# A change to a kernel

A Trainium2 kernel in raw Bass. Each change is traced through the code before it is run; then its result is given, and at the end why.

## The inputs

The reference program's inputs, by name, type and shape:

~~~text
x: float32 [4, 512, 512]
fside_BxS2xS2_0: float32 [4, 512, 512]
ctx_1024: float32 [4, 512, 256]
L0_attn_in_proj_weight: float32 [2048, 512]
L0_attn_conv1d_weight: float32 [1024, 1, 4]
L0_attn_x_proj_weight: float32 [160, 1024]
L0_attn_dt_proj_weight: float32 [1024, 128]
L0_attn_dt_proj_bias: float32 [1024]
L0_attn_A_log: float32 [1024, 16]
L0_attn_D: float32 [1024]
L0_attn_out_proj_weight: float32 [512, 1024]
L0_ffn_gate_w: float32 [16, 512]
L0_ffn_w1: float32 [16, 128, 512]
L0_ffn_w2: float32 [16, 512, 128]
L0_ffn_w3: float32 [16, 128, 512]
L0_ffn_ws_gate: float32 [512, 512]
L0_ffn_ws_up: float32 [512, 512]
L0_ffn_ws_down: float32 [512, 512]
L0_ffn_shared_gate_w: float32 [1, 512]
~~~

## The kernel

This version passes the check below. Parts that the changes do not touch are left out, as marked.

~~~python
from contextlib import ExitStack
import numpy as np
import concourse.bass as bass
from concourse import mybir
F32 = mybir.dt.float32
BF16 = mybir.dt.bfloat16
U32 = mybir.dt.uint32
ALU = mybir.AluOpType
ACT = mybir.ActivationFunctionType
AX = mybir.AxisListType
P = 128
B = 4
T = 512
D = 512
# ... lines 15 to 21 left out
TT = T // P
KD = D // P
NBLK = DI // P
# ... lines 25 to 41 left out
for _b in range(B + 1):
    if _b > 0:
        W_SEQ += [("o", _b - 1, _k) for _k in range(NBLK - 1)]
    if _b < B:
# ... lines 46 to 48 left out
    if _b < B:
# ... lines 50 to 61 left out
PAIR_BEHIND = 3
Y_BEHIND = 5
# ... lines 64 to 83 stand in the diff
          exp_w, out):
    with ExitStack() as ctx:
        def sb(name, shape, dt=F32):
            return ctx.enter_context(nc.sbuf_tensor(name, shape, dt))
        def sem(name):
            return ctx.enter_context(nc.semaphore(name))
        bc_dram = nc.dram_tensor("bc_dram", (2 * NS, T), F32, kind="Internal").ap()
# ... lines 91 to 94 left out
        ones = sb("ones", [P, P])
# ... lines 96 to 102 left out
        dtb = sb("dtb", [P, NBLK])
# ... lines 104 to 111 left out
        x3T = sb("x3T", [P, KD, T])
        delta = sb("delta", [P, NBLK, T])
        u = sb("u", [P, NBLK, T])
        zg = sb("zg", [P, NBLK, T])
        BB = sb("BB", [P, NS, T])
        CB = sb("CB", [P, NS, T])
        du = sb("du", [P, 2, T])
        work = sb("work", [P, 6144])
        pairs = sb("pairs", [P, 4, T])
        etm = sb("etm", [P, 2, T + TAPS - 1])
        xn = sb("xn", [P, TT, D])
        xT = sb("xT", [P, KD, T])
        hm = sb("hm", [P, 2, T])
# ... lines 125 to 130 stand in the diff
        tw = sb("tw", [P, 2, TT])
        sg = sb("sg", [P, TT])
# ... lines 133 to 135 left out
        dBu = work[:, 2048:6144].rearrange("p (s n t) -> p s n t", s=CHUNK_SLOTS, n=2)
        late_pairs = work[:, 0:2048].rearrange("p (s t) -> p s t", s=4)
        prod = [pairs[:, i, :] for i in range(4)] + [late_pairs[:, i, :] for i in range(4)]
# ... lines 139 to 152 left out
        th = etf[:, 0:T].rearrange("p (s t) -> p s t", s=2)
        eT = etf[:, T:2 * T].rearrange("p (s t) -> p s t", s=2)
# ... lines 155 to 169 left out
        base = xT[:, 2, 64:128].rearrange("p (t e) -> p t e", t=TT)
        ranks = xT[:, 2, 128:256].rearrange("p (i t e) -> p i t e", i=2, t=TT)
# ... lines 172 to 180 stand in the diff
        down_ps = [bank[0], bank[3]]
        def gu_bank(v):
            return bank[1 + v % 2] if v < SHARED else bank[2 - (v - SHARED) % 2]
        def rows_bank(r):
            return bank[1] if r < 2 else bank[0]
        def width(v):
            return TH if v < SHARED else P
        R = bank[4:7]
        Y = bank[7]
        S = {n: sem(n) for n in (
# ... lines 191 to 197 stand in the diff
            "x_res o_used xw_in var_ready rstd_ready xn_ready tr_done xc_ps s_arg s_pow diag_ready sbc_ps "
            "rinv_ready wdiag_ready mg_ready wsc_ps wsc_ready q_ready qT_ps qT_ready lin_ps h_ready hth_ready "
            "a_ready x3_ready lg_ps ex_arg ex_ready "
            "linkA linkAN linkLN linkX linkG linkO linkS").split()}
# ... lines 202 to 225 left out
        def _(sp):
            def batch_x(b):
                return x[b].rearrange("(t p) d -> p t d", p=P)
            def load_x(b):
                if b >= 2:
                    sp.wait_ge(S["scattered"], 16 * 2 * TT * (b - 1))
                else:
                    wait(sp, "a_tr_done", TT * b)
                sp.dma_start(xn[:], batch_x(b)).then_inc(S["x_in"], 16)
# ... lines 235 to 305 left out
            def load_experts(be):
                for w in range(SHARED):
                    if w + UP_RING < SHARED:
                        load_up(be, w + UP_RING)
                    if w + DOWN_RING < SHARED:
# ... lines 311 to 319 stand in the diff
                        load_rows(be, j)
                    if 0 <= j - 6 < ROUTED:
# ... lines 322 to 324 left out
            load_x(0)
            weights("xi", 0, 0, W_RING)
            for dst, src in ((cw, conv_w), (dtb, dt_b), (dsk, d_skip), (A_sb, a_log), (xpw, xp_w),
                             (dtw, dt_w), (gatew, gate_w)):
                sp.dma_start(dst[:], src).then_inc(S["const_in"], 16)
            for b in range(B):
# ... lines 331 to 363 left out
            load_experts(B - 1)
            sp.wait_ge(S["out_done"], 16 * B)
        @block.gpsimd
        def _(pool):
            nc.gpsimd.memset(ident[:], 0.0).then_inc(S["zero_done"], 1)
            nc.gpsimd.memset(ones[:], 1.0)
# ... lines 370 to 380 left out
            nc.gpsimd.affine_select(out=earlier[:], in_=ones[:], compare_op=ALU.is_gt, fill=0.0, base=0,
# ... lines 382 to 386 left out
            def head(a):
                power("a_var_ready", a + 1, rstd[:], mv[:, :, 1], halfpow[:, 1, :], "a_rstd_ready")
            def norm(l):
                power("var_ready", l + 1, rstd[:], mv[:, :, 1], halfpow[:, 1, :], "rstd_ready")
            def smooth(m, layer):
# ... lines 392 to 404 stand in the diff
                    smooth(m, 0)
                    smooth(m, 1)
                if a is not None:
                    for i in range(NBLK // 2):
                        softplus(a, i)
                if m is not None:
                    norm(2 * m + 1)
                if a is not None:
                    for i in range(NBLK // 2, NBLK):
                        softplus(a, i)
            def scan_stage(b, scan, experts):
                def du_block(j):
                    pool.wait_ge(S["delta_ready"], NBLK * b + j + 1)
                    pool.wait_ge(S["u_ready"], NBLK * b + j + 1)
                    wait(pool, "dbu_ready", PAIRS * b + NS // 2 * (j - 1))
                    nc.gpsimd.tensor_tensor(du[:, j % 2, :], delta[:, j, :], u[:, j, :], ALU.mult
                                            ).then_inc(S["du_ready"], 1)
                def chunk(k):
                    j, n0 = k // (NS // 2), 2 * (k % (NS // 2))
# ... lines 424 to 429 stand in the diff
                def pair(m):
                    lo, hi = prod[2 * (m % PAIR_SLOTS)], prod[2 * (m % PAIR_SLOTS) + 1]
                    pool.wait_ge(S["prod_done"], UNITS * b + 2 * m + 2)
                    nc.gpsimd.tensor_tensor(lo, lo, hi, ALU.add).then_inc(S["pair_ready"], 1)
                def scatter(i, t):
                    be = b - 1
                    if i == 0 and t == 0:
                        pool.wait_ge(S["route_done"], 2 * (be + 1))
                        pool.wait_ge(S["xn_ready"], TT * 2 * (be + 1))
                        if be == 0:
                            pool.wait_ge(S["xs_zeroed"], 16 * ROUTED)
                        else:
                            for s in range(2):
                                pool.wait_ge(xs_in[s], 16 * ring_uses(be, s))
                    nc.gpsimd.indirect_dma_start(xs_dram[:, :], bass.IndirectOffsetOnAxis(ap=posi[:, i, t:t + 1], axis=0),
                                                 xn[:, t, :], None).then_inc(S["scattered"], 16)
                def gather(i, t):
                    be = b - 1
                    if i == 0 and t == 0:
                        for s in range(2):
                            pool.wait_ge(ys_out[s], 16 * ring_uses(be + 1, s))
                        pool.wait_ge(S["gu_done"], VISITS * (be + 1))
                        pool.wait_ge(S["down_done"], VISITS * (be + 1))
                        pool.wait_ge(S["rows_ps"], ROUTED * (be + 1))
                    nc.gpsimd.indirect_dma_start(back[1 - i][t], None, ys_dram[:, :],
                                                 bass.IndirectOffsetOnAxis(ap=posi[:, i, t:t + 1], axis=0)
                                                 ).then_inc(S["ys_back"], 16)
                for k in range(PAIRS + TAIL):
                    if scan and k < PAIRS:
# ... lines 459 to 461 left out
                            du_block(k // (NS // 2) + 1)
                        chunk(k)
# ... lines 464 to 476 stand in the diff
            for b in range(B):
                phase1(b, b - 1 if b > 0 else None)
                scan_stage(b, True, b > 0)
            phase1(None, B - 1)
            scan_stage(B, False, True)
        @block.scalar
        def _(sc):
            def head(a, t):
                sc.wait_ge(S["a_tr_done"], TT * a + t + 1)
                if a > 1 and t == 0:
                    sc.wait_ge(S["gu_done"], VISITS * (a - 1))
                    for s in range(2):
# ... lines 489 to 494 stand in the diff
                if m < 2:
                    wait(sc, "down_done", VISITS * (a - 1))
                else:
                    sc.wait_ge(S["conv_done"], NBLK * a + m - 1)
                wait(sc, "y_done", NBLK * (a - 1) + m + 1)
                nc.scalar.copy(etm[:, m % 2, TAPS - 1:TAPS - 1 + T], ps[:, :])
                nc.scalar.activation(u[:, m, :], ps[:, :], ACT.Identity, scale=cw[:, m, TAPS - 1:TAPS]
                                     ).then_inc(S["xpad_ready"], 1)
            def silu_x(a, m):
                sc.wait_ge(S["conv_done"], NBLK * a + m + 1)
                nc.scalar.activation(u[:, m, :], u[:, m, :], ACT.Silu).then_inc(S["u_ready"], 1)
            def z(a, m):
                sc.wait_ge(S["z_ps"], NBLK * a + m + 1)
                nc.scalar.activation(zg[:, m, :], bank[6 + m % 2][:, :], ACT.Silu).then_inc(S["z_ready"], 1)
            def bc_dt(a):
                sc.wait_ge(S["bc_ps"], a + 1)
                nc.scalar.copy(bcS, bank[4][0:2 * NS, :]).then_inc(S["bc_ready"], 1)
# ... lines 512 to 543 stand in the diff
                             ew_up.rearrange("p s d -> p (s d)").rearrange("p (t d) -> p t d", t=TT)
                             ).then_inc(S["out_done"], 16)
            def scan_stage(b, scan, experts):
                def decay(c):
                    j, n, q = c // NS, c % NS, UNITS * b + c
                    if n == 0:
                        sc.wait_ge(S["delta_ready"], NBLK * b + j + 1)
                    wait(sc, "prod_done", q - RING + 1)
                    nc.scalar.activation(R[q % RING][:, :], delta[:, j, :], ACT.Exp, scale=A_sb[:, j, n:n + 1]
                                         ).then_inc(S["da_ready"], 1)
                def x3(i):
                    if i == 0:
                        sc.wait_ge(S["tr_done"], 2 * b)
                    nc.scalar.copy(x3T[:, i, :], acc[i][:, :]).then_inc(S["x3_ready"], 1)
                def router():
                    sc.wait_ge(S["ex_arg"], b)
                    nc.scalar.activation(pr[:, 0, :, :], pr[:, 0, :, :], ACT.Exp)
                    nc.scalar.activation(gm[:, 3, :], lg[:, :, NE], ACT.Exp, scale=-1.0).then_inc(S["ex_ready"], 1)
                def rows(r):
                    n = ROUTED * (b - 1) + r
                    sc.wait_ge(S["rows_ps"], n + 1)
                    if r >= 2:
                        sc.wait_ge(S["gu_done"], VISITS * (b - 1) + SHARED + r - 1)
                    nc.scalar.copy(xT[:, n % 2, :], rows_bank(r)[:, :]).then_inc(S["rows_ready"], 1)
                def tanh_g(v):
                    q, n = VISITS * (b - 1) + v, width(v)
                    sc.wait_ge(S["gu_done"], q + 1)
                    wait(sc, "t1_done", q - 1)
                    nc.scalar.activation(th[:, v % 2, 0:n], gu_bank(v)[:, 0:n], ACT.Tanh, scale=0.5
                                         ).then_inc(S["eth_ready"], 1)
                def y_rows(r):
                    n = ROUTED * (b - 1) + r
                    sc.wait_ge(S["down_done"], VISITS * (b - 1) + SHARED + r + 1)
                    if r >= 2:
                        sc.wait_ge(ys_out[n % 2], 16 * (ring_uses(b - 1, n % 2) + r // 2))
                    else:
                        sc.wait_ge(S["route_done"], 2 * b)
                    nc.scalar.copy(ys[n % 2], down_ps[1][:, :]).then_inc(S["y_ready"], 1)
                if scan:
                    decay(0)
                    decay(1)
                for p in range(UNITS + TAIL):
                    if scan and p + 2 < UNITS:
                        decay(p + 2)
                    if experts:
# ... lines 589 to 591 left out
                        if p == ROUTE_EXP_AT:
# ... lines 593 to 596 left out
                        for r in range(ROUTED):
                            if VISIT_AT[SHARED + r] - ROWS_COPY_BEFORE == p:
# ... lines 599 to 604 stand in the diff
                for t in range(TT):
                    i = TT * side + t
                    nc.scalar.activation(src[:, t, :], src[:, t, :], ACT.Identity, scale=rr[:, 2, i:i + 1],
                                         bias=magic[:, 0:1]).then_inc(S["mg_ready"], 1)
            def weight_scales(m, layer):
                sc.wait_ge(S["wsc_ps"], 2 * m + layer + 1)
                nc.scalar.copy(wsc, acc[2][:, :]).then_inc(S["wsc_ready"], 1)
            def gates(m):
                for t in range(TT):
                    sc.wait_ge(S["h_ready"], TT * m + t + 1)
                    nc.scalar.activation(hth[:, t, :], x1n[:, t, 0:INT], ACT.Silu).then_inc(S["hth_ready"], 1)
# ... lines 616 to 621 stand in the diff
                        nc.scalar.activation(A_sb[:], A_sb[:], ACT.Exp).then_inc(S["a_exp"], 1)
                    xi(a, 0)
# ... lines 624 to 626 left out
                    silu_x(a, 1)
                    for i in range(3, NBLK - 1):
# ... lines 629 to 635 stand in the diff
                    weight_scales(m, 0)
# ... lines 637 to 663 stand in the diff
                if b > 0:
                    store(b - 1)
            phase1(None, B - 1)
            scan_stage(B, False, True)
            store(B - 1)
        @block.vector
        def _(ve):
# ... lines 671 to 673 left out
            def norm_stats(l, src, st, mv, var_ready, link):
# ... lines 675 to 678 left out
                for t in range(TT):
                    link.mark(V.bn_aggr(mv[:, t, :], st[:, t, :]))
                link.wait()
                V.tensor_scalar(mv[:, :, 1], mv[:, :, 1], EPS_LN, None, ALU.add).then_inc(S[var_ready], 1)
                assert link.n == LINKS["LN"], ("LN", link.n)
            def norm_apply(l, src, dst, mv, rstd, var_ready, rstd_ready, xn_ready):
                ve.wait_ge(S[rstd_ready], l + 1)
                ve.wait_ge(S[var_ready], l + 1)
                for t in range(TT):
                    V.tensor_scalar(dst[:, t, :], src[:, t, :], mv[:, t, 0:1], rstd[:, t:t + 1],
                                    ALU.subtract, ALU.mult).then_inc(S[xn_ready], 1)
# ... lines 690 to 697 stand in the diff
                if m == 0:
                    link(V.memset(etm[:, :, 0:TAPS - 1], 0.0))
                ve.wait_ge(S["xpad_ready"], NBLK * a + m + 1)
                for j in range(TAPS - 1):
                    ins = V.scalar_tensor_tensor(out=u[:, m, :], in0=xp[:, j:j + T], scalar=cw[:, m, j:j + 1],
                                                 in1=u[:, m, :], op0=ALU.mult, op1=ALU.add)
# ... lines 704 to 716 stand in the diff
                    ve.wait_ge(S["da_ready"], q + 1)
                    ve.wait_ge(S["dbu_ready"], PAIRS * b + c // 2 + 1)
                    V.tensor_tensor_scan(R[q % RING][:, :], R[q % RING][:, :], dBu[:, c // 2 % CHUNK_SLOTS, c % 2, :],
                                         0.0, ALU.mult, ALU.add).then_inc(S["scan_done"], 1)
                def product(c):
# ... lines 722 to 725 left out
                    V.tensor_tensor(prod[c % (2 * PAIR_SLOTS)], R[q % RING][:, :], CB[:, n, :], ALU.mult
                                    ).then_inc(S["prod_done"], 1)
                def gated(j):
                    ve.wait_ge(S["nsum_done"], PAIRS * b + NS // 2 * (j + 1))
                    V.scalar_tensor_tensor(out=Y[:, :], in0=u[:, j, :], scalar=dsk[:, j:j + 1], in1=Y[:, :],
                                           op0=ALU.mult, op1=ALU.add).then_inc(S["linkS"], 1)
                    ve.wait_ge(S["linkS"], NBLK * b + j + 1)
                    V.tensor_tensor(zg[:, j, :], Y[:, :], zg[:, j, :], ALU.mult).then_inc(S["y_done"], 1)
                def expert_gate(v):
# ... lines 735 to 737 left out
                    V.scalar_tensor_tensor(out=eT[:, v % 2, 0:n], in0=th[:, v % 2, 0:n], scalar=1.0,
                                           in1=gu_bank(v)[:, 0:n], op0=ALU.add, op1=ALU.mult
                                           ).then_inc(S["t1_done"], 1)
                def expert_up(v):
                    q, n = VISITS * (b - 1) + v, width(v)
                    ve.wait_ge(S["t1_done"], q + 1)
                    V.tensor_tensor(eT[:, v % 2, 0:n], eT[:, v % 2, 0:n], gu_bank(v)[:, n:2 * n], ALU.mult
                                    ).then_inc(S["t2_done"], 1)
                def finish_shared(half):
                    ve.wait_ge(S["down_done"], VISITS * (b - 1) + NSH * (half + 1))
                    for i in range(TT // 2):
                        t = half * TT // 2 + i
                        V.scalar_tensor_tensor(out=x2[:, t, :], in0=down_ps[i][:, :], scalar=sg[:, t:t + 1],
                                               in1=x2[:, t, :], op0=ALU.mult, op1=ALU.add).then_inc(S["shared_done"], 1)
                def combine(i):
# ... lines 753 to 755 left out
                    for t in range(TT):
# ... lines 757 to 760 left out
                        V.scalar_tensor_tensor(out=back[1 - i][t], in0=back[1 - i][t], scalar=tw[:, i, t:t + 1],
                                               in1=x2[:, t, :] if i == 0 else back[1][t],
                                               op0=ALU.mult, op1=ALU.add).then_inc(S["mix_done"], 1)
                link = Chain(ve, "linkG", LINKS["G"] * (b - 1)) if experts else None
                for p in range(UNITS + TAIL):
                    if scan and p < UNITS:
                        scan_unit(p)
                    if scan and 1 <= p <= UNITS:
                        product(p - 1)
                    if scan and p >= NS + Y_BEHIND and p % NS == Y_BEHIND:
                        gated(p // NS - 1)
# ... lines 772 to 781 stand in the diff
                            if VISIT_AT[v] + T2_BEHIND == p:
                                expert_up(v)
# ... lines 784 to 789 left out
                    if scan and b + 1 < B:
# ... lines 791 to 797 stand in the diff
                def __init__(self, b, layer):
# ... lines 799 to 803 left out
                def link(self, first):
                    done = COLUMN_LINKS + (sum(QUANT_LINKS[0]) if self.layer else 0) + sum(QUANT_LINKS[self.layer][:first])
                    return Chain(ve, "linkX", (COLUMN_LINKS + sum(map(sum, QUANT_LINKS))) * self.b + done)
                def reduce(self):
# ... lines 808 to 817 left out
                    V.tensor_tensor(col[:, 3, 0:kt], col[:, 0, 0:kt], col[:, self.inv, 0:kt], ALU.mult
# ... lines 819 to 830 left out
                def scales(self):
                    link = self.link(2)
                    for side, (src, row) in enumerate(((self.x, acc[1]), (self.w, acc[0]))):
# ... lines 834 to 844 left out
                        V.reciprocal(rr[:, 2, r0:r0 + TT], rr[:, 1, r0:r0 + TT]).then_inc(S["rinv_ready"], 1)
# ... lines 846 to 849 left out
                def integers(self):
                    for i in range(2 * TT):
                        ve.wait_ge(S["mg_ready"], 2 * TT * self.r + i + 1)
                        src, o = (self.x if i < TT else self.w)[:, i % TT, :], (i % TT) * self.width
                        V.tensor_scalar(q_rows[i // TT][:, o:o + self.width], src, MAGIC, QMAX,
                                        ALU.subtract, ALU.min).then_inc(S["q_ready"], 1)
# ... lines 856 to 862 left out
                def scaled(self, t, ready):
                    ve.wait_ge(S["lin_ps"], TT * self.r + t + 1)
                    V.scalar_tensor_tensor(out=x1n[:, t, :], in0=acc[t][:, :], scalar=rr[:, 1, t:t + 1], in1=wsc,
                                           op0=ALU.mult, op1=ALU.mult).then_inc(S[ready], 1)
            def residual(b):
# ... lines 868 to 870 left out
                for t in range(TT):
                    V.tensor_tensor(x2[:, t, :], x1n[:, t, :], acc[t][:, :], ALU.add).then_inc(S["linkO"], 1)
# ... lines 873 to 885 left out
            def gated_rows(m):
                for t in range(TT):
                    ve.wait_ge(S["hth_ready"], TT * m + t + 1)
                    V.tensor_tensor(act[:, t, :], hth[:, t, :], x1n[:, t, INT:D], ALU.mult).then_inc(S["a_ready"], 1)
            def second_residual(m, q):
# ... lines 891 to 893 left out
                for t in range(TT):
                    ve.wait_ge(S["linkO"], link_o + TT + t + 1)
                    V.tensor_tensor(x2[:, t, :], x2[:, t, :], x1n[:, t, :], ALU.add).then_inc(S["linkO"], 1)
# ... lines 897 to 899 left out
            def rows_norm(m, l):
                if l % 2 == 1:
                    ve.wait_ge(S["a_tr_done"], TT * min(l // 2 + 2, B))
                norm_apply(l, x2, xn if l % 2 else x1n, mv, rstd, "var_ready", "rstd_ready", "xn_ready")
            def phase1(a, m):
# ... lines 905 to 935 left out
                if m is not None:
                    q0.transposed()
                    ve.wait_ge(S["wsc_ready"], q0.r + 1)
                    for t in range(TT):
                        q0.scaled(t, "h_ready")
                    gated_rows(m)
# ... lines 942 to 971 stand in the diff
            def logits(b, link):
                ve.wait_ge(S["lg_ps"], b + 1)
                link(V.tensor_copy(lg, bank[0][:, 0:TT * (NE + 1)].rearrange("p (t e) -> p t e", t=TT)))
                link(V.tensor_reduce(gm[:, 0, :], lg[:, :, 0:NE], AX.X, ALU.max))
                V.tensor_tensor(pr[:, 0, :, :], lg[:, :, 0:NE], rows(gm[:, 0, :]), ALU.subtract
                                ).then_inc(S["ex_arg"], 1)
            def choice(b, link, step):
                link.wait()
                if step == 0:
                    ve.wait_ge(S["ex_ready"], b + 1)
                    link.mark(V.tensor_reduce(gm[:, 1, :], pr[:, 0, :, :], AX.X, ALU.add))
                    link.mark(V.tensor_scalar(gm[:, 3, :], gm[:, 3, :], 1.0, None, ALU.add))
                elif step == 1:
                    link.mark(V.reciprocal(gm[:, 2, :], gm[:, 1, :]))
                    link.mark(V.reciprocal(gm[:, 3, :], gm[:, 3, :]))
                elif step == 2:
                    link.mark(V.tensor_tensor(pr[:, 0, :, :], pr[:, 0, :, :], rows(gm[:, 2, :]), ALU.mult))
                    link.mark(V.tensor_scalar(sg[:], gm[:, 3, :], 0.5, None, ALU.mult))
                elif step == 3:
                    carrier()
                    for t in range(TT):
                        link.mark(V.max(top[:, t, :], pr[:, 0, t, :]))
                elif step == 4:
                    carrier()
                    for t in range(TT):
                        link.mark(V.max_index(topi[:, t, :], top[:, t, :], pr[:, 0, t, :]))
                    link.mark(V.tensor_tensor(gm[:, 4, :], top[:, :, 0], top[:, :, 1], ALU.add))
                elif step == 5:
                    link.mark(V.tensor_copy(topf, topi[:, :, 0:2]))
                    link.mark(V.reciprocal(gm[:, 5, :], gm[:, 4, :]))
                else:
                    for i in range(2):
                        link.mark(V.tensor_tensor(
                            pr[:, 1 + i, :, :], iota[:, 0:NE].rearrange("p (o e) -> p o e", o=1).broadcast_to([P, TT, NE]),
                            rows(topf[:, :, i]), ALU.is_equal))
                        link.mark(V.scalar_tensor_tensor(out=tw[:, i, :], in0=top[:, :, i], scalar=0.5, in1=gm[:, 5, :],
                                                         op0=ALU.mult, op1=ALU.mult))
                    link.wait()
                    V.tensor_tensor(pr[:, 0, :, :], pr[:, 1, :, :], pr[:, 2, :, :], ALU.add
                                    ).then_inc(S["route_ready"], 1)
            def places(b, link, step):
# ... lines 1013 to 1019 left out
                elif step == 1:
                    ve.wait_ge(S["rank_copied"], b + 1)
                    link(V.tensor_copy(base[:, 1, :], count[:, 0, :]))
                    link(V.tensor_tensor(base[:, 2, :], base[:, 1, :], count[:, 1, :], ALU.add))
                    link(V.tensor_tensor(base[:, 3, :], base[:, 2, :], count[:, 2, :], ALU.add))
                    link.mark(V.tensor_tensor(cnt[:, 0, :], base[:, 3, :], count[:, 3, :], ALU.add))
                elif step == 2:
                    link.mark(V.tensor_scalar(cnt[:, 1, :], cnt[:, 0, :], 1.0 / P, 0.5 - 0.5 / P, ALU.mult, ALU.add))
                    link.mark(V.tensor_tensor(place, rank, base, ALU.add))
                elif step == 3:
                    link(V.tensor_scalar(cnt[:, 1, :], cnt[:, 1, :], MAGIC, None, ALU.add))
                    link.mark(V.tensor_scalar(cnt[:, 1, :], cnt[:, 1, :], MAGIC, None, ALU.subtract))
                elif step == 4:
                    link(V.tensor_tensor_scan(cnt[:, 2, :], ones_row[:], cnt[:, 1, :], 0.0, ALU.mult, ALU.add))
                    link.mark(V.tensor_tensor(cnt[:, 3, :], cnt[:, 2, :], cnt[:, 1, :], ALU.subtract))
# ... lines 1035 to 1037 left out
                elif step == 5:
                    link.mark(V.scalar_tensor_tensor(
                        out=place, in0=cnt[:, 3, :].rearrange("p (o e) -> p o e", o=1).broadcast_to([P, TT, NE]),
                        scalar=float(P), in1=place, op0=ALU.mult, op1=ALU.add))
                    link.mark(V.tensor_reduce(tef, behind, AX.X, ALU.add))
                elif step == 6:
                    for i in range(2):
                        link.mark(V.tensor_tensor(pr[:, 1 + i, :, :], pr[:, 1 + i, :, :], place, ALU.mult))
                    V.tensor_scalar(te[0:1, 0:ROUTED], tef, float(NE - 1), None, ALU.min
                                    ).then_inc(S["route_done"], 1)
                else:
# ... lines 1049 to 1055 stand in the diff
            ve.wait_ge(S["const_done"], 4)
            for b in range(B):
                phase1(b, b - 1 if b > 0 else None)
                scan_stage(b, True, b > 0)
            phase1(None, B - 1)
            scan_stage(B, False, True)
        @block.tensor
        def _(pe):
# ... lines 1064 to 1071 left out
            def head(a, t):
                pe.wait_ge(S["a_xn_ready"], TT * a + t + 1)
# ... lines 1074 to 1077 left out
                for k in range(KD):
                    ins = nc.tensor.transpose(bank[4 + t % 2][:, k * P:(k + 1) * P], xn[:, t, k * P:(k + 1) * P],
# ... lines 1080 to 1085 left out
            def xi(a, m):
                ps = bank[6 + m % 2]
# ... lines 1088 to 1098 left out
            def z(a, m):
                if m < 2:
                    pe.wait_ge(S["xpad_ready"], NBLK * a + NBLK - 1 + m)
                else:
                    pe.wait_ge(S["z_ready"], NBLK * a + m - 1)
                slot = weights_in("z", a, m)
                for k in range(KD):
                    ins = mm(bank[6 + m % 2][:, :], wst[:, slot, k * P:(k + 1) * P], xT[:, k, :],
                             start=(k == 0), stop=(k == KD - 1))
                ins.then_inc(S["z_ps"], 1)
            def bc_dt(a, k):
                pe.wait_ge(S["u_ready"], NBLK * a + k + 1)
                bc = mm(bank[4][0:2 * NS, :], xpw[:, k, DTR:DTR + 2 * NS], u[:, k, :], start=(k == 0), stop=(k == NBLK - 1))
                dt = mm(bank[5][:, :], xpw[:, k, 0:DTR], u[:, k, :], start=(k == 0), stop=(k == NBLK - 1))
                if k == NBLK - 1:
                    bc.then_inc(S["bc_ps"], 1)
                    dt.then_inc(S["dt_ps"], 1)
            def dl(a, m):
                if m < 2:
                    pe.wait_ge(S["bc_ready"], a + 1)
                    pe.wait_ge(S["dt_ready"], a + 1)
                else:
                    pe.wait_ge(S["relu_ready"], NBLK * a + m - 1)
                mm(bank[4 + m % 2][:, :], dtw[:, m * P:(m + 1) * P], dtT, start=True, stop=True).then_inc(S["dl_ps"], 1)
            def scan_stage(b, scan, experts):
                if scan:
                    pe.wait_ge(S["z_ready"], NBLK * (b + 1))
# ... lines 1126 to 1138 left out
                def rank():
                    pe.wait_ge(S["route_ready"], b)
                    pe.wait_ge(S["t2_done"], VISITS * (b - 1) + RANK_VISIT - 1)
# ... lines 1142 to 1216 left out
            def diag_rows(m, layer):
                kt = (KD, 2)[layer]
                for side, (dst, d0) in enumerate(((acc[1], 4), (acc[0], 0))):
                    pe.wait_ge(S["diag_ready"], 2 * (KD + 2) * m + (2 * KD if layer else 0) + kt * (side + 1))
                    for i in range(kt):
                        ins = mm(dst[:, i * P:(i + 1) * P], ones[:], dg[:, d0 + i, :], start=True, stop=True)
                    ins.then_inc(S["sbc_ps"], 1)
            def scale_rows(m, layer):
                pe.wait_ge(S["wdiag_ready"], TT * (2 * m + layer + 1))
                for i in range(TT):
                    ins = mm(acc[2][:, i * P:(i + 1) * P], ones[:], dg[:, i, :], start=True, stop=True)
                ins.then_inc(S["wsc_ps"], 1)
# ... lines 1229 to 1267 left out
            def phase1(a, m):
# ... lines 1269 to 1274 left out
                if a is not None:
# ... lines 1276 to 1279 left out
                    bc_dt(a, 0)
                if m is not None:
                    norm_transposes(2 * m, x1n, acc, "xn_ready", "tr_done")
                if a is not None:
                    xi(a, 3)
                    bc_dt(a, 1)
                if a is not None:
                    xi(a, 4)
                    bc_dt(a, 2)
                    xi(a, 5)
                if m is not None:
                    diag_rows(m, 0)
                if a is not None:
                    bc_dt(a, 3)
# ... lines 1294 to 1325 stand in the diff
                if m is not None:
# ... lines 1327 to 1339 stand in the diff
            phase1(None, B - 1)
            scan_stage(B, False, True)
def kernel(**a):
# ... lines 1343 to 1359 left out
    arrays = {
# ... lines 1361 to 1364 left out
        "dt_w": np.ascontiguousarray(a["L0_attn_dt_proj_weight"].T),
# ... lines 1366 to 1386 left out
~~~

## The check

Each version is built for the chip and then run in the instruction-level simulator with its race detector on. The run must end, and the outputs must be finite and agree with the reference within bounds. A version can fail by a data race, a semaphore race, a deadlock, NaN or inf, wrong values, a read of memory that it has not written, or a refusal by the build. The simulator fills memory that was never written with NaN and refuses most reads of bytes that still belong to an earlier tile. The race detector takes semaphore waits and drains, with what follows from them, as order. Queue order serves between TensorE's matmuls and transposes, except in the row-tile case below; on another engine it does not order a compute instruction's write after an earlier compute instruction's read, whatever the distance. It also counts as data races, when nothing orders them, two engines on one PSUM bank and 32-partition quadrant, reads included; two matmuls from different row tiles of one tiling mode into one bank and quadrant; and two Pool instructions in which different Q7 cores both read or both write the same 16 partitions, the cores being counted from each operand's start partition. A wait on an engine's compute instruction covers its earlier compute instructions. Most reads of SBUF or PSUM bytes last written under another tensor's name are refused, padding included.

## Change 1, to the kernel above

~~~diff
--- before.py
+++ after.py
@@ -64,20 +64,20 @@
 TAIL = 8
 LOGITS_AT = 2
 ROUTE_AT = 5
-ROUTE_EXP_AT = 9
-ROUTE_PROB_AT = 10
-ROUTE_POS_AT = 20
-RANK_AT = 18
-RANK_VISIT = 4
-SCATTER_AT = 16
-GATHER_AT = 60
+ROUTE_EXP_AT = 6
+ROUTE_PROB_AT = 8
+RANK_AT = 14
+RANK_VISIT = 3
+ROUTE_POS_AT = 16
+SCATTER_AT = 11
+GATHER_AT = 59
 COMBINE_AT = 130
 STATS_AT = 60
 NORM_AT = 66
 OUT_AT = 113
 def nsum_at(m):
     return 2 * m + (7 if m % (NS // 2) == 0 else 5)
-LINKS = {"A": 1 + 2 * NBLK + NBLK, "LN": 8, "G": 40}
+LINKS = {"A": 1 + 2 * NBLK + 2 * NBLK, "LN": 8, "G": 40}
 COLUMN_LINKS = 10
 QUANT_LINKS = ((4 + 1, 2, 18), (2 + 1, 2, 18))
 def build(nc, x, w_in, conv_w, xp_w, dt_w, dt_b, a_log, d_skip, out_w, gu_w, gu_wT, dn_w, dn_wT, gate_w,
@@ -125,6 +125,7 @@
         st = sb("st", [P, TT, 6])
         mv = sb("mv", [P, TT, 2])
         rstd = sb("rstd", [P, TT])
+        shift = sb("shift", [P, TT])
         col = sb("col", [P, 9, 4])
         rr = sb("rr", [P, 3, 2 * TT])
         posi = sb("posi", [P, 2, TT], U32)
@@ -172,9 +173,8 @@
         tef = xT[0:1, 1, 384:384 + ROUTED]
         behind = xT[0:1, 1, 0:ROUTED * NE].rearrange("p (s e) -> p s e", s=ROUTED)
         sp_e = [pairs[:, i, :] for i in range(4)]
-        sp_inv = [late_pairs[:, i, :] for i in range(4)]
-        sp_ln = [work[:, 2048 + i * T:2048 + (i + 1) * T] for i in range(4)]
-        sp_w = [work[:, 4096 + i * T:4096 + (i + 1) * T] for i in range(4)]
+        sp_w = [late_pairs[:, i, :] for i in range(4)]
+        sp_ln = [work[:, 4096 + i * T:4096 + (i + 1) * T] for i in range(4)]
         bank = [ctx.enter_context(nc.psum_tensor(f"bank{i}", [P, 512], F32)) for i in range(8)]
         acc = bank[0:4]
         accb = [t[:, :].bitcast(BF16) for t in acc]
@@ -191,7 +191,7 @@
             "const_in zero_done ident_done const_done a_exp init "
             "x_in a_var_ready a_rstd_ready a_xn_ready a_tr_done xT_ready "
             "xi_ps xpad_ready conv_done u_ready z_ps z_ready bc_ps bc_ready bc_out dt_ps dt_ready dl_ps "
-            "sp_abs sp_exp relu_ready sp_w_ready sp_ln_ready sp_inv_ready sp_err_ready sum_ready delta_ready "
+            "sp_abs sp_exp relu_ready sp_w_ready sp_ln_ready sp_err_ready delta_less delta_ready a_shift_ready "
             "du_ready dbu_ready da_ready scan_done prod_done pair_ready nsum_done y_done "
             "rows_ps rows_ready gu_done eth_ready t1_done t2_done down_done shared_done y_ready "
             "mix_done out_done zeros xs_zeroed scattered ys_back route_ready rank_ps rank_copied route_done "
@@ -311,9 +311,9 @@
                         load_down(be, w + DOWN_RING)
                 sp.wait_ge(S["scattered"], 16 * 2 * TT * (be + 1))
                 sp.wait_ge(S["dl_ps"], NBLK * min(be + 2, B))
-                if be + 2 < B:
-                    load_x(be + 2)
                 for j in range(ROUTED + 6):
+                    if j == 3 and be + 2 < B:
+                        load_x(be + 2)
                     if 0 <= j - 3 < ROUTED:
                         load_down(be, SHARED + j - 3)
                     if j < ROUTED:
@@ -392,13 +392,9 @@
                 kt = (KD, 2)[layer]
                 power("s_arg", 2 * m + layer + 1, col[:, 4, 0:kt], col[:, 3, 0:kt], halfpow[:, 0, 0:kt], "s_pow")
             def softplus(a, m):
-                pool.wait_ge(S["sp_ln_ready"], NBLK * a + m + 1)
-                nc.gpsimd.tensor_tensor(delta[:, m, :], delta[:, m, :], sp_ln[m % 4], ALU.add
-                                        ).then_inc(S["sum_ready"], 1)
-                pool.wait_ge(S["sum_ready"], NBLK * a + m + 1)
                 pool.wait_ge(S["sp_err_ready"], NBLK * a + m + 1)
-                nc.gpsimd.tensor_tensor(delta[:, m, :], delta[:, m, :], sp_w[m % 4], ALU.subtract
-                                        ).then_inc(S["delta_ready"], 1)
+                nc.gpsimd.tensor_tensor(delta[:, m, :], delta[:, m, :], sp_e[m % 4], ALU.subtract
+                                        ).then_inc(S["delta_less"], 1)
             def phase1(a, m):
                 if m is not None:
                     norm(2 * m)
@@ -424,6 +420,8 @@
                     pool.wait_ge(S["du_ready"], NBLK * b + j + 1)
                     pool.wait_ge(bcast[n0 // 4], 32 * (b + 1))
                     wait(pool, "scan_done", UNITS * b + 2 * (k - CHUNK_SLOTS + 1))
+                    if k == 2:
+                        pool.wait_ge(S["delta_ready"], NBLK * (b + 1))
                     nc.gpsimd.tensor_tensor(
                         dBu[:, k % CHUNK_SLOTS, :, :], du[:, j % 2:j % 2 + 1, :].broadcast_to([P, 2, T]),
                         BB[:, n0:n0 + 2, :], ALU.mult).then_inc(S["dbu_ready"], 1)
@@ -464,13 +462,12 @@
                     if scan and 0 <= k - PAIR_BEHIND < PAIRS:
                         pair(k - PAIR_BEHIND)
                     if experts:
-                        for t in range(TT):
-                            if k == SCATTER_AT + t:
-                                scatter(0, t)
-                                scatter(1, t)
-                            if k == GATHER_AT + t:
-                                gather(0, t)
-                                gather(1, t)
+                        for i in range(2):
+                            for t in range(TT):
+                                if k == SCATTER_AT + i:
+                                    scatter(i, t)
+                                if k == GATHER_AT + i:
+                                    gather(i, t)
                     if scan and b + 1 < B and k == STATS_AT // 2 + 1:
                         head(b + 1)
             head(0)
@@ -489,6 +486,11 @@
                         sc.wait_ge(ys_out[s], 16 * ring_uses(a - 1, s))
                 nc.scalar.copy(xT[:, :, t * P:(t + 1) * P],
                                bank[4 + t % 2][:, :].rearrange("p (k t) -> p k t", k=KD)).then_inc(S["xT_ready"], 1)
+            def head_apply(a, t):
+                sc.wait_ge(S["x_in"], 16 * (a + 1))
+                sc.wait_ge(S["a_shift_ready"], a + 1)
+                nc.scalar.activation(xn[:, t, :], xn[:, t, :], ACT.Identity, scale=rstd[:, t:t + 1],
+                                     bias=shift[:, t:t + 1]).then_inc(S["a_xn_ready"], 1)
             def xi(a, m):
                 ps = bank[6 + m % 2]
                 sc.wait_ge(S["xi_ps"], NBLK * a + m + 1)
@@ -512,32 +514,22 @@
                 sc.wait_ge(S["dt_ps"], a + 1)
                 wait(sc, "mix_done", 2 * TT * (a - 1))
                 nc.scalar.copy(dtT, bank[5][:, :]).then_inc(S["dt_ready"], 1)
-            def softplus(a, pair):
-                ms = (2 * pair, 2 * pair + 1)
+            def softplus(a, group):
+                ms = range(4 * group, 4 * group + 4)
                 for m in ms:
-                    ps = bank[4 + m % 2]
                     sc.wait_ge(S["dl_ps"], NBLK * a + m + 1)
                     if m >= 4:
-                        sc.wait_ge(S["delta_ready"], NBLK * a + m - 3)
-                    nc.scalar.activation(sp_e[m % 4], ps[:, :], ACT.Abs, bias=dtb[:, m:m + 1]
+                        sc.wait_ge(S["delta_less"], NBLK * a + m - 3)
+                    nc.scalar.activation(sp_e[m % 4], bank[4 + m % 2][:, :], ACT.Abs, bias=dtb[:, m:m + 1]
                                          ).then_inc(S["sp_abs"], 1)
                 for m in ms:
                     sc.wait_ge(S["sp_abs"], NBLK * a + m + 1)
                     nc.scalar.activation(sp_e[m % 4], sp_e[m % 4], ACT.Exp, scale=-1.0).then_inc(S["sp_exp"], 1)
                 for m in ms:
-                    nc.scalar.activation(delta[:, m, :], bank[4 + m % 2][:, :], ACT.Relu, bias=dtb[:, m:m + 1]
-                                         ).then_inc(S["relu_ready"], 1)
-                for m in ms:
-                    sc.wait_ge(S["sp_exp"], NBLK * a + m + 1)
-                    nc.scalar.activation(sp_w[m % 4], sp_e[m % 4], ACT.Identity, bias=ones[:, 0:1]
-                                         ).then_inc(S["sp_w_ready"], 1)
-                for m in ms:
                     sc.wait_ge(S["sp_w_ready"], NBLK * a + m + 1)
+                    if m >= 4:
+                        sc.wait_ge(S["delta_ready"], NBLK * a + m - 3)
                     nc.scalar.activation(sp_ln[m % 4], sp_w[m % 4], ACT.Ln).then_inc(S["sp_ln_ready"], 1)
-                for m in ms:
-                    sc.wait_ge(S["sp_ln_ready"], NBLK * a + m + 1)
-                    nc.scalar.activation(sp_inv[m % 4], sp_ln[m % 4], ACT.Exp, scale=-1.0
-                                         ).then_inc(S["sp_inv_ready"], 1)
             def store(be):
                 sc.wait_ge(S["mix_done"], 2 * TT * (be + 1))
                 sc.dma_start(out[be].rearrange("(t p) d -> p t d", p=P),
@@ -599,6 +591,10 @@
                                 rows(r)
                             if VISIT_AT[SHARED + r] + Y_COPY_BEHIND == p:
                                 y_rows(r)
+                    if scan and b + 1 < B:
+                        for t in range(TT):
+                            if p == NORM_AT + 2 + 2 * t:
+                                head_apply(b + 1, t)
             def magic_rows(m, layer, side):
                 src = ((x1n, guw), (act, dnw))[layer][side]
                 sc.wait_ge(S["rinv_ready"], 2 * (2 * m + layer) + side + 1)
@@ -616,6 +612,8 @@
             def phase1(a, m):
                 if a is not None:
                     for t in range(TT):
+                        if a == 0:
+                            head_apply(a, t)
                         head(a, t)
                     if a == 0:
                         sc.wait_ge(S["const_in"], 16 * 7)
@@ -629,7 +627,6 @@
                         xi(a, i)
                         silu_x(a, i - 1)
                     xi(a, NBLK - 1)
-                    z(a, 0)
                 if m is not None:
                     magic_rows(m, 0, 0)
                     magic_rows(m, 0, 1)
@@ -637,27 +634,21 @@
                 if a is not None:
                     silu_x(a, NBLK - 2)
                     silu_x(a, NBLK - 1)
+                    bc_dt(a)
+                if m is not None:
+                    gates(m)
+                if a is not None:
+                    z(a, 0)
                     z(a, 1)
-                    bc_dt(a)
-                if m is not None:
-                    gates(m)
-                if a is not None:
                     softplus(a, 0)
-                    z(a, 2)
-                    z(a, 3)
-                    softplus(a, 1)
                 if m is not None:
                     magic_rows(m, 1, 0)
                     magic_rows(m, 1, 1)
                     weight_scales(m, 1)
                 if a is not None:
-                    z(a, 4)
-                    z(a, 5)
-                    softplus(a, 2)
-                if a is not None:
-                    z(a, 6)
-                    z(a, 7)
-                    softplus(a, 3)
+                    for i in range(2, NBLK):
+                        z(a, i)
+                    softplus(a, 1)
             for b in range(B):
                 phase1(b, b - 1 if b > 0 else None)
                 scan_stage(b, True, b > 0)
@@ -690,8 +681,11 @@
             def head_stats(a):
                 ve.wait_ge(S["x_in"], 16 * (a + 1))
                 norm_stats(a, xn, st, mv, "a_var_ready", Chain(ve, "linkAN", LINKS["LN"] * a))
-            def head_apply(a):
-                norm_apply(a, xn, xn, mv, rstd, "a_var_ready", "a_rstd_ready", "a_xn_ready")
+            def head_shift(a):
+                ve.wait_ge(S["a_rstd_ready"], a + 1)
+                ve.wait_ge(S["a_var_ready"], a + 1)
+                V.scalar_tensor_tensor(out=shift[:], in0=mv[:, :, 0], scalar=-1.0, in1=rstd[:],
+                                       op0=ALU.mult, op1=ALU.mult).then_inc(S["a_shift_ready"], 1)
             linkA = [Chain(ve, "linkA", LINKS["A"] * a) for a in range(B)]
             def conv(a, m):
                 link, xp = linkA[a], etm[:, m % 2, :]
@@ -704,13 +698,28 @@
                     if j < TAPS - 2:
                         link(ins)
                 ins.then_inc(S["conv_done"], 1)
+            def relu(a, m):
+                ve.wait_ge(S["sp_abs"], NBLK * a + m + 1)
+                V.tensor_scalar(delta[:, m, :], bank[4 + m % 2][:, :], dtb[:, m:m + 1], 0.0, ALU.add, ALU.max
+                                ).then_inc(S["relu_ready"], 1)
+            def one_more(a, m):
+                ve.wait_ge(S["sp_exp"], NBLK * a + m + 1)
+                if m >= 4:
+                    ve.wait_ge(S["sp_ln_ready"], NBLK * a + m - 3)
+                V.tensor_scalar(sp_w[m % 4], sp_e[m % 4], 1.0, None, ALU.add).then_inc(S["sp_w_ready"], 1)
+            def lost(a, m):
+                link, i = linkA[a], m % 4
+                ve.wait_ge(S["sp_w_ready"], NBLK * a + m + 1)
+                link(V.scalar_tensor_tensor(out=sp_e[i], in0=sp_w[i], scalar=1.0, in1=sp_e[i],
+                                            op0=ALU.subtract, op1=ALU.subtract))
+                if m > 0:
+                    ve.wait_ge(S["sp_err_ready"], NBLK * a + m)
+                link(V.reciprocal(du[:, 1, :], sp_w[i]))
+                V.tensor_tensor(sp_e[i], sp_e[i], du[:, 1, :], ALU.mult).then_inc(S["sp_err_ready"], 1)
             def softplus(a, m):
-                link, i = linkA[a], m % 4
                 ve.wait_ge(S["sp_ln_ready"], NBLK * a + m + 1)
-                link(V.scalar_tensor_tensor(out=sp_w[i], in0=sp_w[i], scalar=1.0, in1=sp_e[i],
-                                            op0=ALU.subtract, op1=ALU.subtract))
-                ve.wait_ge(S["sp_inv_ready"], NBLK * a + m + 1)
-                V.tensor_tensor(sp_w[i], sp_w[i], sp_inv[i], ALU.mult).then_inc(S["sp_err_ready"], 1)
+                ve.wait_ge(S["delta_less"], NBLK * a + m + 1)
+                V.tensor_tensor(delta[:, m, :], delta[:, m, :], sp_ln[m % 4], ALU.add).then_inc(S["delta_ready"], 1)
             def scan_stage(b, scan, experts):
                 def scan_unit(c):
                     q = UNITS * b + c
@@ -772,10 +781,12 @@
                     if experts:
                         if p == ROUTE_AT:
                             logits(b - 1, link)
-                        if ROUTE_PROB_AT <= p < ROUTE_PROB_AT + 7:
-                            choice(b - 1, link, p - ROUTE_PROB_AT)
-                        if ROUTE_POS_AT <= p < ROUTE_POS_AT + 8:
-                            places(b - 1, link, p - ROUTE_POS_AT)
+                        for step in range(7):
+                            if p == ROUTE_PROB_AT + step // 2:
+                                choice(b - 1, link, step)
+                        for step in range(8):
+                            if p == ROUTE_POS_AT + step // 2:
+                                places(b - 1, link, step)
                         for v in range(VISITS):
                             if VISIT_AT[v] + T1_BEHIND == p:
                                 expert_gate(v)
@@ -791,7 +802,7 @@
                         if p == STATS_AT:
                             head_stats(b + 1)
                         if p == NORM_AT:
-                            head_apply(b + 1)
+                            head_shift(b + 1)
                 if experts:
                     assert link.n == LINKS["G"], ("G", link.n)
             class Quant:
@@ -942,30 +953,37 @@
                     q1.reduce()
                     q1.diag()
                 if a is not None:
-                    softplus(a, 0)
+                    for i in range(4):
+                        relu(a, i)
                 if m is not None:
                     q1.scales()
                 if a is not None:
-                    softplus(a, 1)
+                    for i in range(4):
+                        one_more(a, i)
+                    for i in range(4):
+                        lost(a, i)
                 if m is not None:
                     q1.integers()
                 if a is not None:
-                    softplus(a, 2)
+                    for i in range(4):
+                        softplus(a, i)
                 if m is not None:
                     q1.transposed()
                 if a is not None:
-                    softplus(a, 3)
+                    for i in range(4, 8):
+                        relu(a, i)
                 if m is not None:
                     ve.wait_ge(S["wsc_ready"], q1.r + 1)
                     second_residual(m, q1)
                     row_stats(m, 2 * m + 1)
                     rows_norm(m, 2 * m + 1)
                 if a is not None:
-                    softplus(a, 4)
-                    softplus(a, 5)
-                if a is not None:
-                    softplus(a, 6)
-                    softplus(a, 7)
+                    for i in range(4, 8):
+                        one_more(a, i)
+                    for i in range(4, 8):
+                        lost(a, i)
+                    for i in range(4, 8):
+                        softplus(a, i)
                     assert linkA[a].n == LINKS["A"], ("A", linkA[a].n)
             def rows(ap):
                 return ap.rearrange("p (t o) -> p t o", o=1).broadcast_to([P, TT, NE])
@@ -1049,7 +1067,7 @@
                     link(V.tensor_reduce(posf, pr[:, 1:3, :, :], AX.X, ALU.add))
                     V.tensor_copy(posi[:], posf).then_inc(S["route_done"], 1)
             head_stats(0)
-            head_apply(0)
+            head_shift(0)
             ve.wait_ge(S["const_in"], 16 * 7)
             ve.wait_ge(S["a_exp"], 1)
             V.tensor_scalar(A_sb[:], A_sb[:], -1.0, None, ALU.mult).then_inc(S["init"], 1)
@@ -1294,32 +1312,36 @@
                     xi(a, 6)
                     bc_dt(a, 4)
                     xi(a, 7)
-                    z(a, 0)
                     bc_dt(a, 5)
                 if m is not None:
                     scale_rows(m, 0)
                 if a is not None:
-                    z(a, 1)
+                    bc_dt(a, 6)
                 if m is not None:
                     integers(m, 0)
                 if a is not None:
-                    bc_dt(a, 6)
                     bc_dt(a, 7)
                 if m is not None:
                     linear(m, 0)
                 if a is not None:
                     dl(a, 0)
                     dl(a, 1)
+                    z(a, 0)
+                    dl(a, 2)
+                    dl(a, 3)
                 if m is not None:
                     gated_rows(m)
                 if a is not None:
+                    z(a, 1)
+                if m is not None:
+                    diag_rows(m, 1)
+                if a is not None:
                     z(a, 2)
-                    dl(a, 2)
+                if m is not None:
+                    scale_rows(m, 1)
+                if a is not None:
                     z(a, 3)
-                    dl(a, 3)
-                if m is not None:
-                    diag_rows(m, 1)
-                    scale_rows(m, 1)
+                if m is not None:
                     integers(m, 1)
                 if a is not None:
                     z(a, 4)
@@ -1327,13 +1349,12 @@
                     linear(m, 1)
                 if a is not None:
                     dl(a, 4)
+                    dl(a, 5)
                     z(a, 5)
-                    dl(a, 5)
-                if a is not None:
+                    dl(a, 6)
+                    dl(a, 7)
                     z(a, 6)
-                    dl(a, 6)
                     z(a, 7)
-                    dl(a, 7)
             for b in range(B):
                 phase1(b, b - 1 if b > 0 else None)
                 scan_stage(b, True, b > 0)
~~~

### Trace

1. Hunks in order.
 - Constants: expert-stage trips move; `LINKS["A"]` becomes 1 + 2·NBLK + 2·NBLK.
 - New SBUF `shift` [P, TT].
 - `sp_w` moves to late_pairs, `sp_ln` to work 4096 and up; `sp_inv` goes.
 - Semaphores: `sum_ready` and `sp_inv_ready` go; `delta_less` and `a_shift_ready` arrive.
 - SP: `load_x(be + 2)` moves into the routed loop at j == 3.
 - Pool: `softplus` shrinks to one subtract; `chunk` gains a delta_ready wait; scatter/gather are regrouped.
 - Scalar: `head_apply`; `softplus` works in groups of four; Relu leaves; phase1 is reordered.
 - Vector: `head_shift`, `relu`, `one_more`, `lost`, a new `softplus`; two routing steps per trip; phase1 is reordered.
 - TensorE: `dl` and `z` are reordered over banks 4 to 7.

2. Link count. `conv` makes one memset link at m = 0 and two links per block (j = 0 and 1, if TAPS is 4), as the constant 1 + 2·NBLK says. `lost` makes two link calls for each of 8 blocks, 16 in all. The total 1 + 16 + 16 equals the new constant, so the assert holds. Routing runs 7 and 8 steps as before: step // 2 covers trips 8 to 11 and 16 to 19. `LINKS["G"]` stays 40.

3. Head for a = 0. `head_shift` waits for a_rstd_ready 1 and a_var_ready 1, then writes `shift` and increments a_shift_ready. Scalar `head_apply(0, t)` waits for x_in 16 and a_shift_ready 1, writes `xn[:, t, :]`, and increments a_xn_ready. TensorE `head(0, t)` waits for a_xn_ready t + 1. Is `shift` read before it is written? No: a_shift_ready comes from the writer itself. Does the in-place write race with the bn_stats reads of xn? Those reads lead through link waits to the a_var_ready increment, which `head_shift` waits for. Scalar then runs `head(0, t)`, which waits for a_tr_done t + 1; TensorE posts that after its transposes of t, which wait for head_apply t. No cycle there. The ACTIVATE with [P,1] scale and bias is legal in the Trainium skill's ScalarE page (`func(scale * in + bias)`, pointer operands allowed).

4. Operands. `relu` reads one PSUM input plus a [P,1] scalar and writes SBUF; that fits VectorE. `lost` has SBUF inputs starting at partition 0. `V.reciprocal` into `du[:, 1, :]` is written before it is read. Nothing illegal appears.

5. Banks 4 and 5. `dl(a, m)` writes `bank[4 + m % 2]`; Abs (scalar) then relu (vector) read it. `relu` waits for `sp_abs` NBLK·a + m + 1, so the two readers are ordered. `dl(a, m)` for m ≥ 2 waits for `relu_ready` NBLK·a + m − 1, that is, relu of m − 2, which covers Abs of m − 2 too. There is no bank conflict. That protection now passes through the vector engine and sp_abs, so the queue orders need a run by hand.

6. TensorE phase1, a = 0, m None, after `bc_dt(0, 7)`: dl 0, dl 1, z 0, dl 2, dl 3, z 1, z 2, z 3, z 4, dl 4, and so on. dl 0 and dl 1 need bc_ready 1 and dt_ready 1. z 0 needs xpad_ready 7. dl 2 needs `relu_ready` ≥ 1. z 1 needs xpad_ready 8, but stands behind dl 2 and dl 3 in the queue.

7. Scalar phase1, a = 0: silu_x 6, silu_x 7, `bc_dt(0)`, `z(0, 0)`, `z(0, 1)`, then `softplus(0, 0)`. `bc_dt` waits for bc_ps 1 and dt_ps 1, which TensorE posts at block 7 before dl 0; it passes, giving bc_ready and dt_ready 1. `z(0, 0)` waits for z_ps 1; TensorE's z 0 posts it after dl 1, so it passes. `z(0, 1)` runs `sc.wait_ge(S["z_ps"], NBLK * a + m + 1)`, that is, z_ps ≥ 2.

8. Who brings z_ps to 2? Only `ins.then_inc(S["z_ps"], 1)` in TensorE's `z`, called once so far. The second call is z 1, behind dl 2. dl 2 waits at `pe.wait_ge(S["relu_ready"], NBLK * a + m - 1)` for 1.

9. Who brings relu_ready to 1? The scalar Relu with that increment is removed. The printed producer is now vector `relu(0, 0)`, which starts with `ve.wait_ge(S["sp_abs"], NBLK * a + m + 1)`, sp_abs ≥ 1. sp_abs is incremented only by Abs in scalar `softplus(0, 0)`, queued after `z(0, 1)`.

10. Could reordering break the cycle? The waits stand on in-order sequencers. The reorder in the Trainium skill's TensorE page concerns only LDWEIGHTS pulled ahead of in-flight MATMULs; MATMULs stay in program order, and a z 1 matmul cannot overtake dl 2's wait. ScalarE is strict FIFO. So: scalar waits for z_ps 2 → TensorE z 1 behind dl 2 → relu_ready 1 → vector relu → sp_abs 1 → scalar softplus behind `z(0, 1)`. The old order put z 1 on TensorE before any dl, and Relu on the scalar queue; both escapes are gone.

11. Is it reached in the first batch? Vector reaches relu 0 after its convs; Pool waits at sp_err_ready 1, which cannot come. Final values at the stop: z_ps 1, dl_ps 2, sp_abs 0, relu_ready 0. With a > 0 the same four lines would close the same cycle.

12. Other places, briefly. `sp_ln` at work 4096 and up overlaps dBu slots from 2048 up; `if k == 2: pool.wait_ge(S["delta_ready"], ...)` stands before chunk 2, the first to write there, as slots 0 and 1 hold 2048 floats. `du[:, 1, :]` is rewritten by du_block(1), whose own delta_ready wait asks only for NBLK·b + 2, while `lost` for later blocks uses the same half; NBLK·b + 2 is reached before group 1's `lost`. Pool itself issues the group-1 subtracts first, each after its sp_err_ready, so all those uses are over. Moving load_x behind routed rows delays a load only. These all lie behind the stop.

13. Weighing. The cycle across scalar, TensorE and vector holds on every schedule in the first phase1, before any scan or expert stage. Nothing traced earlier races or reads unwritten bytes, and the build-time link assert holds. The expected first failure is a deadlock in batch 0, with TensorE at dl 2.

Verdict before the run: it deadlocks (chance of passing: 3 in 100).

### Result

The version deadlocked.

~~~text
DeadlockException: Deadlock detected!
simulate(): machine quiescent with 45 timeline(s) still parked — deadlock:
  core 0 I-15261: parked on SemWait { wait: SyncWait { sync_type: semaphore, id: 126, ant_name: Some("relu_ready"), wait_mode: sem_ge_imm, wait_value: Some(1), wait_reg: None }, receive_overhead_ns: 29 }
  core 0 I-4016: parked on SemWait { wait: SyncWait { sync_type: semaphore, id: 129, ant_name: Some("sp_err_ready"), wait_mode: sem_ge_imm, wait_value: Some(1), wait_reg: None }, receive_overhead_ns: 35 }
[cut]
~~~

## Trying a fix

Steps 7 to 10 found this: I-15261 is dl 2 awaiting `relu_ready` 1, and I-4016 is Pool awaiting `sp_err_ready` 1; the message is cut. The same slip recurs: scalar `z(a, 6)` precedes Abs 4, while TensorE z 6 follows dl 6. TensorE must issue both z calls earlier.

~~~diff
--- before.py
+++ after.py
@@ -1328,11 +1328,9 @@
                     dl(a, 1)
                     z(a, 0)
+                    z(a, 1)
                     dl(a, 2)
                     dl(a, 3)
                 if m is not None:
                     gated_rows(m)
-                if a is not None:
-                    z(a, 1)
-                if m is not None:
                     diag_rows(m, 1)
                 if a is not None:
@@ -1352,8 +1350,8 @@
                     dl(a, 5)
                     z(a, 5)
+                    z(a, 6)
+                    z(a, 7)
                     dl(a, 6)
                     dl(a, 7)
-                    z(a, 6)
-                    z(a, 7)
             for b in range(B):
                 phase1(b, b - 1 if b > 0 else None)
~~~

With z 1 before dl 2, and z 6 and z 7 before dl 6, the scalar queue reaches both Abs groups without needing a later TensorE call. The z calls keep their own order, so the weight ring and banks 6 and 7 are used as before. No count or space changes. The remaining risk lies behind the stop: the moved `load_x`, the denser routing steps, and `rstd` now read by the scalar engine, each resting partly on left-out lines. Chance of passing: 75 in 100.

The patched version deadlocked.

~~~text
DeadlockException: Deadlock detected!
simulate(): machine quiescent with 74 timeline(s) still parked — deadlock:
  core 0 I-10055: parked on SemWait { wait: SyncWait { sync_type: semaphore, id: 167, ant_name: Some("xc_ps"), wait_mode: sem_ge_imm, wait_value: Some(1), wait_reg: None }, receive_overhead_ns: 7 }
  core 0 I-10056: parked on DeviceAcquire { device: Engine { engine: DVE, component: WAIT_STAGE }, role: OTHER, parts: DeviceParts { mask: 65535, mode: 0 } }
  core 0 I-10058: parked on DeviceAcquire { device: Engine { engine: DVE, component: WAIT_STAGE }, role: OTHER, parts: DeviceParts { mask: 65535, mode: 0 } }
  core 0 I-10060: parked on DeviceAcquire { device: Engine { engine: DVE, component: WAIT_STAGE }, role: OTHER, parts: DeviceParts { mask: 65535, mode: 0 } }
[cut]
~~~

### A second try, on top of the first

The first fault's names are gone, and another that it hid shows; the message is cut. I-10055 waits for `xc_ps` 1, on a DVE queue. The wait and its producer are in left-out lines; likely the wait is in `q1.reduce()` at m = 0, and TensorE `gated_rows(m)` posts it. TensorE puts `gated_rows(m)` behind dl 2, which with a = 1 waits for `relu_ready` 8 + 1. The change moved that increment into vector `relu(1, 0)`, queued after `q1.reduce()` and `q1.diag()`, and moved `dl(a, 2)` ahead of `gated_rows(m)`. That closes a second cycle. The repair must let `gated_rows(m)` issue before dl 2. `diag_rows(m, 1)` may stay behind dl 3, since vector runs its four relu calls before `q1.scales()`.

~~~diff
--- before.py
+++ after.py
@@ -1329,8 +1329,10 @@
                     z(a, 0)
                     z(a, 1)
+                if m is not None:
+                    gated_rows(m)
+                if a is not None:
                     dl(a, 2)
                     dl(a, 3)
                 if m is not None:
-                    gated_rows(m)
                     diag_rows(m, 1)
                 if a is not None:
~~~

Scalar `gates(m)` stands before its z calls, so `gated_rows(m)` can get its inputs without any relu. Then `q1.reduce()` and `q1.diag()` finish, relu 0 and relu 1 release dl 2 and dl 3, and `diag_rows(m, 1)` feeds `q1.scales()`. The later group's dl calls follow `linear(m, 1)`, so the same knot does not recur there. The unknowns are the left-out producer and the expert stage, where `load_x` and routing moved and have not yet run. Chance of passing: 72 in 100.

The patched version passed the check.

The pass, after a first run that got past the batch 0 stop at `relu_ready` 1, bears out both cures, though not on a chip; the first try's two hunks were not run apart. The place of `xc_ps` was inferred, since its wait and its producer are in left-out lines. "The first fault's names are gone" is not supported: the list is cut, and by the second try's own account dl 2 would be parked on `relu_ready` again, now for 9. "TensorE must issue both z calls earlier" is false: scalar could call them after the Abs groups. "The repair must let" is too: relu 0 and 1 could precede `q1.reduce()`. The patch gives up issuing dl 2 and 3 before `gated_rows(m)`.

## Why change 1 failed

The deciding rule comes from the code: each queue stops at its unmet wait, so a producer may not stand behind a consumer that is waiting, through other queues, for it. The passing kernel issued `z(a, 1)` before dl 2, so the scalar queue could reach `softplus(a, 0)`.

The second fault falls under the same rule, across TensorE and Vector. Before the change, TensorE ran `gated_rows(m)` before dl 2, and Relu stood on the scalar queue, so dl 2 needed nothing that Vector queued behind `q1.reduce()`. The change gave up both. It shows only where a and m are both present, from batch 1 on.

A chip would hang too (not run); the Trainium skill's "Debugging Trainium Hangs" names unsatisfiable semaphore waits as a cause.

The trace in hindsight. Steps 7 to 10 decided it. One remark in step 10 does not hold: Relu on the scalar queue was no escape, since it too stood in `softplus(a, 0)`, behind `z(a, 1)`; only TensorE's early z 1 kept the old order free of that cycle. Step 11's Pool wait at `sp_err_ready` 1 is confirmed. The `TAPS` value in step 2 was a guess, and step 3's claim of no cycle there rested partly on left-out lines.

The trace missed two more cycles. One is at z 6 and dl 6, in the same batch. The other needs both halves of phase1, and step 11 carried only the first cycle over to a > 0 without following Vector's order around `q1.reduce()`. The first forecast missed it too, placing the remaining risk in `load_x`, routing and `rstd`. The pass of the patched version shows that none of those, nor step 12's `du` and `sp_ln` doubts, was a fault the check finds.

To carry over. When a producer moves to another engine or a queue is reordered, follow each wait that this touches back through every queue and check that no step on the way sits behind a consumer of the waiting queue's later work; repeat this for every group of the loop, not only the first, and for every batch in which another stage's calls stand between them.
